# A change to a kernel

A Trainium2 kernel in raw Bass for eight cores. Each change is traced through the code before it is run; then its result is given, and at the end why.

## The inputs

From the reference program:

~~~python
kernel_name = 'mk_seq_postln_d1_jaxref_2048_57afba'
def setup_inputs(seed: int = 0):
    np.random.seed(seed)
    _w = jnp.asarray
    def _L0_attn_setup():
        import jax, jax.numpy as jnp
        import numpy as np
        B, SQ, H = (2, 2048, 2048)
        NH = 16
        HN = H // NH
        key = jax.random.key(seed)
        ks = jax.random.split(key, 6)
        query = jax.random.normal(ks[0], (B, SQ, H), dtype=jnp.float32)
        k_in = jax.random.normal(ks[1], (B, SQ, H), dtype=jnp.float32)
        v_in = jax.random.normal(ks[2], (B, SQ, H), dtype=jnp.float32)
        Wqkv = jax.random.normal(ks[3], (3 * H, H), dtype=jnp.float32) * (1.0 / np.sqrt(H))
        Wproj = jax.random.normal(ks[4], (H, H), dtype=jnp.float32) * (1.0 / np.sqrt(H))
        bproj = jnp.zeros((H,), dtype=jnp.float32)
        return {'query': query, 'key': k_in, 'value': v_in, 'Wqkv': Wqkv, 'Wproj': Wproj, 'bproj': bproj}
    _L0_attn_in = _L0_attn_setup()
    def _L0_ffn_setup():
        import jax, jax.numpy as jnp
        import numpy as np
        _FP4_LUT = jnp.array([0.0, 0.5, 1.0, 1.5, 2.0, 3.0, 4.0, 6.0, -0.0, -0.5, -1.0, -1.5, -2.0, -3.0, -4.0, -6.0], dtype=jnp.float32)
        GROUP_SIZE = 128
        EPS = 1e-06
        def _dequant_fp4(packed_i32, scales_f16, group_size):
            out_f, in_p = packed_i32.shape
            w = packed_i32.astype(jnp.uint32)
            shifts = jnp.arange(8, dtype=jnp.uint32) * 4
            nib = w[:, :, None] >> shifts & jnp.uint32(15)
            vals = _FP4_LUT[nib.astype(jnp.int32)].reshape(out_f, in_p * 8)
            s = scales_f16.astype(jnp.float32).T
            s_full = jnp.repeat(s, group_size, axis=1)
            return vals * s_full
        key = jax.random.key(seed)
        k1, k2, k3, k4, k5 = jax.random.split(key, 5)
        B, S, H, I = (4, 2048, 2048, 5632)
        x = jax.random.normal(k1, (B, S, H), dtype=jnp.float32)
        gate_up_packed = jax.random.randint(k2, (2 * I, H // 8), 0, 2147483647, dtype=jnp.int32)
        gate_up_scales = jax.random.uniform(k3, (H // GROUP_SIZE, 2 * I), dtype=jnp.float32).astype(jnp.float16)
        down_packed = jax.random.randint(k4, (H, I // 8), 0, 2147483647, dtype=jnp.int32)
        down_scales = jax.random.uniform(k5, (I // GROUP_SIZE, H), dtype=jnp.float32).astype(jnp.float16)
        return {'x': x, 'gate_up_packed': gate_up_packed, 'gate_up_scales': gate_up_scales, 'down_packed': down_packed, 'down_scales': down_scales}
    _L0_ffn_in = _L0_ffn_setup()
    _d = {
        "L0_attn_query": _L0_attn_in["query"],
        "L0_attn_key": _L0_attn_in["key"],
        "L0_attn_value": _L0_attn_in["value"],
        "L0_attn_Wqkv": _L0_attn_in["Wqkv"],
        "L0_attn_Wproj": _L0_attn_in["Wproj"],
        "L0_attn_bproj": _L0_attn_in["bproj"],
        "L0_ffn_gate_up_packed": _L0_ffn_in["gate_up_packed"],
        "L0_ffn_gate_up_scales": _L0_ffn_in["gate_up_scales"],
        "L0_ffn_down_packed": _L0_ffn_in["down_packed"],
        "L0_ffn_down_scales": _L0_ffn_in["down_scales"],
    }
    _x0 = _d["L0_attn_query"]
    _d["L0_attn_query"] = jax.random.normal(jax.random.fold_in(jax.random.key(seed), 1), (4, 4096, 2048), dtype=_x0.dtype)
    del _x0
    return _d
~~~

## The kernel

This version passes the check below. Parts that the changes do not touch are left out, as marked.

~~~python
import collections
import math
import numpy as np
import concourse.bass as bass
import concourse.mybir as mybir
from concourse.bass_utils import run_bass_kernel_spmd
F32 = mybir.dt.float32
F16 = mybir.dt.float16
BF16 = mybir.dt.bfloat16
I32 = mybir.dt.int32
U16 = mybir.dt.uint16
AF = mybir.ActivationFunctionType
AX = mybir.AxisListType
ALU = mybir.AluOpType
B, SQ, H, NH, HN, I = 4, 4096, 2048, 16, 128, 5632
TOK = SQ // 2
HC = H // 128
NORM = 1.0 / math.sqrt(HN)
SLOTS = 8
STEPS = 128
CHUNKS = 8
GROUPS = 40
GROUP_UNITS = 32
STEP_UNITS = 10
QBLOCKS = STEPS // 16
# ... lines 26 to 33 stand in the diff
PAIR_BANKS = (0, 2, 6, 4)
def group_offset(ch):
    return 6 * ch if ch <= 4 else 24 + 4 * (ch - 4)
def group_kinds(ch):
    return ("K0", "K1", "V0", "V1", "Q0", "Q1") if ch < 4 else ("K0", "K1", "V0", "V1")
def step_of(n):
    s, i = divmod(n, STEPS)
# ... lines 41 to 46 stand in the diff
def groups_done(n):
    if n < 0:
        return GROUPS
    s, i = divmod(n, STEPS)
# ... lines 51 to 53 left out
def weights_stored(u):
    return 16 * sum(1 if v < GU_OPS else 2 for v in range(u % 2, u + 1, 2))
# ... lines 56 to 58 left out
def res_slot(r):
    return 3 if r == TILES - 1 else r % 3
def down_base(ch, oc):
    return (ch * 4 + oc) * 14
# ... lines 63 to 76 stand in the diff
def pool_sems(nc, tag):
    return {**{n: nc.alloc_semaphore(tag + n) for n in POOL_ONE},
            **{n: several(nc, tag + n, k) for n, k in POOL_SEVERAL.items()}}
# ... lines 80 to 85 left out
class Mem:
    def __init__(self, nc):
        def dram(name, shape, dt, kind="Internal"):
            return nc.dram_tensor(name, shape, dt, kind=kind).ap()
        ein = "ExternalInput"
        self.d_x = dram("xc", [B, CHUNKS, 128, HC, 512], F32, ein)
        self.d_xrows = dram("xrows", [TOK, H], F32, ein)
# ... lines 93 to 99 stand in the diff
        self.d_dsc = dram("dsc", [2 * DN_UT, 128, 1024], F16, ein)
        self.d_out = dram("out", [TOK, H], F32, "ExternalOutput")
        self.d_ctx = dram("ctx_scr", [TOK, H], BF16)
        self.d_wgu = dram("wgu_scr", [GU_OPS, 128, 4096], BF16)
# ... lines 104 to 114 stand in the diff
        self.statY = [at(c0 + 544 + 96 * j, f"statY{j}", [128, 4, 6], F32) for j in range(4)]
        self.aggY = [at(c0 + 928 + 32 * j, f"aggY{j}", [128, 2], F32) for j in range(4)]
        self.msY = [at(c0 + 1056 + 32 * j, f"msY{j}", [128, 2], F32) for j in range(4)]
        self.rmsY = [at(c0 + 1184 + 32 * j, f"rmsY{j}", [128, 1], F32) for j in range(4)]
        self.aggF = [at(c0 + 1312 + 32 * j, f"aggF{j}", [128, 2], F32) for j in range(4)]
        self.rstdF = [at(c0 + 1440 + 32 * j, f"rstdF{j}", [128, 1], F32) for j in range(4)]
        r1 = 18112
# ... lines 122 to 129 stand in the diff
        r3 = r2 + 41088
        r4 = r3 + 41088
        r5 = r4 + 32768
        self.K = [at(r, f"K{j}", [128, 2, SQ], BF16) for j, r in enumerate((r2, r3))]
        self.V = [at(r + 16384, f"V{j}", [128, 32, 2, 129], BF16) for j, r in enumerate((r2, r3))]
        self.Q = [at(r + 32896, f"Q{j}", [128, 2, TOK], BF16) for j, r in enumerate((r2, r3))]
        self.xr = [at(r2 + 8192 * j, f"xr{j}", [128, H], F32) for j in range(2)]
        self.r1 = at(r2 + 16384, "r1", [128, H], F32)
        self.h1f = [at(r2 + 24576 + 8192 * j, f"h1f{j}", [128, H], F32) for j in range(2)]
        self.y = [at(r2 + 8192 * j, f"y{j}", [128, H], F32) for j in range(4)]
        self.wgu = [at(r3 + 8192 * j, f"wgu{j}", [128, 4, 4, 256], BF16) for j in range(WGU_RING)]
        self.pk = [at(r4 + 2048 * j, f"pk{j}", [128, 512], I32) for j in range(2)]
        self.sc = [at(r4 + 4096 + 2048 * j, f"sc{j}", [128, 1024], F16) for j in range(2)]
# ... lines 143 to 149 stand in the diff
        self.res = [at(r2 + 32768, "res0", [128, H], F32),
                    at(r3 + 32768, "res1", [128, H], F32),
                    at(r4 + 16384, "res2", [128, H], F32),
# ... lines 153 to 159 left out
        self.rcpx = at(r5 + 11648, "rcpx", [128, 4], F32)
        self.okb = at(r5 + 11680, "okb", [128, 1], BF16)
        self.flag = at(r5 + 11712, "flag", [128, 1], I32)
# ... lines 163 to 169 stand in the diff
        self.epsF = at(r5 + 10336, "epsF", [128, 1], F32)
        def psum(name, cols):
            return nc.alloc_psum_tensor(name, [128, cols], F32)
# ... lines 173 to 175 left out
    def bank(self, b):
        t, o = ((self.pS[0], b) if b < 2 else (self.pS[1], b - 2) if b < 4
                else (self.pC, b - 4) if b < 6 else (self.pJ[b - 6], 0))
        return t[:, o * 512:(o + 1) * 512]
    def weights(self, u):
        return self.bits[u % 2][:].bitcast(BF16)
def pe_projections(t, S, M, s):
    pair = s % 2
    for ch in range(CHUNKS):
        gc = s * CHUNKS + ch
        x = M.x[gc % 2]
        for k, kind in enumerate(group_kinds(ch)):
            g = s * GROUPS + group_offset(ch) + k
            out = M.bank(6 + g % 2)
            h = int(kind[1])
            if g >= 2:
                t.wait_ge(S.proj_evac, g - 1)
            if s == 0 and ch == 0 and kind == "V0":
                t.wait_ge(S.wv_in, 16)
            if s == 0 and ch == 0 and kind == "Q0":
                t.wait_ge(S.wq_in, 16)
            if s == 1 and ch == 0 and kind == "K0":
                t.wait_ge(S.w1_in, 48)
            if kind[0] == "V":
                for tt in range(2):
                    for hc in range(HC):
                        mm = t.matmul(out[:, tt * 256:(tt + 1) * 256],
                                      x[:, hc, (2 * h + tt) * 128:(2 * h + tt + 1) * 128],
                                      M.wq[:, pair, 1, hc, :],
                                      start=(hc == 0), stop=(hc == HC - 1), skip_group_check=True)
                        if tt == 1 and hc == HC - 1:
                            mm.then_inc(S.proj_done, 1)
                        yield 1
            else:
                part = 0 if kind[0] == "K" else 2
                for hc in range(HC):
                    if kind == "K0" and hc % 4 == 0:
                        t.wait_ge(S.x_in[(gc % 2) * 4 + hc // 4], 16 * (gc // 2 + 1))
                        if s == 0 and ch == 0:
                            t.wait_ge(S.wk_in[hc // 4], 16)
                    mm = t.matmul(out, M.wq[:, pair, part, hc, h * 128:(h + 1) * 128],
                                  x[:, hc, :], start=(hc == 0), stop=(hc == HC - 1))
                    if hc == HC - 1:
                        mm.then_inc(S.proj_done, 1)
# ... lines 220 to 225 stand in the diff
                i = ((2 * s + l) * 16 + qt) * 8 + kc
                if i >= 2:
                    t.wait_ge(S.max_read, i - 1)
# ... lines 229 to 233 left out
def pe_flag(t, S, M):
    t.wait_ge(S.ok_done, 1)
    t.matmul(M.bank(4)[:, 0:1], M.ones[:], M.okb[:], start=True, stop=True).then_inc(S.ok_sum, 1)
def pe_scores(t, S, M, n, exact):
    s, l, qc, p = step_of(n)
    if l == 0 and qc == 0 and p % 2 == 0:
        t.wait_ge(S.proj_evac, s * GROUPS + group_offset(p // 2 + 1))
    if n >= 2:
        t.wait_ge(S.exp_done, n - 1)
    for h in range(2):
        kt = 2 * p + h
        mm = t.matmul(M.pS[n % 2][:, h * 512:(h + 1) * 512],
                      M.K[s % 2][:, l, kt * 128:(kt + 1) * 128],
                      M.Q[s % 2][:, l, qc * 512:(qc + 1) * 512], start=True, stop=not exact)
        if exact:
            mm = t.matmul(M.pS[n % 2][:, h * 512:(h + 1) * 512], M.ones[0:3, :],
                          M.nrow[:, l, qc * 512:(qc + 1) * 512], start=False, stop=True)
    mm.then_inc(S.scores_done, 1)
def pe_context(t, S, M, n):
    s, l, qc, p = step_of(n)
    t.wait_ge(S.exp_done, n + 1)
    if n == 0:
        t.wait_ge(S.consts, 1)
    if p == 0 and n >= 16:
        t.wait_ge(S.ctx_evac, n // 16)
    for h in range(2):
        for qt in range(4):
            o = (qt // 2) * 512 + (qt % 2) * 129
            mm = t.matmul(M.pC[:, o:o + 129],
                          M.P[n % 3][:, h * 512 + qt * 128:h * 512 + (qt + 1) * 128],
                          M.V[s % 2][:, 2 * p + h, l, :],
                          start=(p == 0 and h == 0 and qt % 2 == 0),
# ... lines 266 to 315 stand in the diff
    if op == 0:
        t.wait_ge(S.h1t_in[ch % 2], 64 * (ch // 2 + 1))
    if op >= 4:
        t.wait_ge(S.h_done, kc - 3)
# ... lines 320 to 330 stand in the diff
                      start=(kt == 0), stop=(kt == HC - 1))
    mm.then_inc(S.gate_done, 1)
    for kt in range(HC):
        mm = t.matmul(M.bank(b + 1), w[:, kt % 4, kt // 4, 128:256], M.h1T[ch % 2][:, :, kt, :],
                      start=(kt == 0), stop=(kt == HC - 1))
    mm.then_inc(S.up_done, 1)
def pe_down(t, S, M, ch, oc):
    for ut in range(DN_UT):
        du = (ch * 4 + oc) * DN_UT + ut
        t.wait_ge(S.wd_in[du % WD_RING], 16 * (du // WD_RING + 1))
        if oc == 0:
            if ut == 0:
                t.wait_ge(S.h_done, GU_OPS * ch + 42)
            t.wait_ge(S.h_done, GU_OPS * ch + 4 * ut + 4)
# ... lines 345 to 348 left out
        for tt in range(4):
            for j in range(4):
                mm = t.matmul(M.bank((oc % 2) * 4 + tt),
# ... lines 352 to 354 left out
            if ut == DN_UT - 1 or tt == 3:
                mm.then_inc(S.down_done, 1)
def pe_down_last(t, S, M):
    first = (4 * FCH - 1) * DN_UT
    t.wait_ge(S.y_evac, 16 * (FCH - 1) + 8)
    for tt in range(4):
        for ut in range(DN_UT):
            du = first + ut
            if tt == 0 and ut < WD_RING:
                t.wait_ge(S.wd_in[du % WD_RING], 16 * (du // WD_RING + 1))
            elif tt == 0:
                t.wait_ge(S.wdx_in[ut - WD_RING], 16)
            w = M.wd[du % WD_RING] if ut < WD_RING else M.wdx[ut - WD_RING]
            for j in range(4):
                mm = t.matmul(M.bank(4 + tt), M.hffnT[:, 4 * ut + j, tt * 128:(tt + 1) * 128],
                              w[:, j, :], start=(ut == 0 and j == 0),
                              stop=(ut == DN_UT - 1 and j == 3))
        mm.then_inc(S.down_done, 1)
def pe_program(t, S, M, exact):
    for _ in pe_projections(t, S, M, 0):
        pass
    for s in range(SLOTS):
        if exact:
            pe_row_max(t, S, M, s)
        if exact or s == 0:
# ... lines 380 to 414 stand in the diff
def act_proj_evac(a, S, M, g):
    s, k = divmod(g, GROUPS)
    ch = 0
# ... lines 418 to 422 left out
    if s >= 2 and k == 0:
        a.wait_ge(S.pv_done, (s - 1) * STEPS)
    bank = M.bank(6 + g % 2)
    if kind[0] == "V":
        kt = 4 * ch + 2 * h
        out = M.V[s % 2][:, kt:kt + 2, :, 0:128]
        bank = bank.rearrange("p (t l d) -> p t l d", t=2, l=2)
    else:
        out = (M.K if kind[0] == "K" else M.Q)[s % 2][:, h, ch * 512:(ch + 1) * 512]
    a.copy(out=out, in_=bank).then_inc(S.proj_evac, 1)
def act_exp(a, S, M, n):
    a.wait_ge(S.scores_done, n + 1)
    if n >= 3:
# ... lines 436 to 460 stand in the diff
        a.wait_ge(S.h_done, kc - 1)
    a.activation(out=M.sg[kc % 2][:], in_=M.bank(PAIR_BANKS[kc % 4]), func=AF.Silu, bias=0.0,
                 scale=2.0 ** 14).then_inc(S.silu_done, 1)
def act_y_evac(a, S, M, ch, oc):
    for tt in range(4):
        last = ch == FCH - 1 and oc == 3
        a.wait_ge(S.down_done, down_base(ch, oc) + (1 if last else DN_UT) + tt)
        if oc == 0 and ch >= 1:
            a.wait_ge(S.f_part, 8 * (ch - 1) + 2 * tt + 1)
        a.copy(out=M.y[tt][:, oc * 512:(oc + 1) * 512],
               in_=M.bank((oc % 2) * 4 + tt)).then_inc(S.y_evac, 1)
def act_program(a, S, M, exact):
    a.wait_ge(S.consts, 1)
    g = 0
# ... lines 475 to 500 stand in the diff
    v.wait_ge(S.pk_in[u % 2], 32 * (u // 2 + 1))
    if u >= 2:
        v.wait_ge(S.wt_stored[u % 2], weights_stored(u - 2))
    pk = M.pk[u % 2][:]
    bits = M.bits[u % 2]
    for j in range(4):
# ... lines 507 to 510 left out
        mm = v.tensor_scalar(out=M.sgn[:, j * 512:(j + 1) * 512], in0=pk,
                             scalar1=12 - 4 * j, scalar2=0x80008000 - (1 << 32),
                             op0=ALU.logical_shift_left, op1=ALU.bitwise_and)
    mm.then_inc(S.deq_part, 1)
# ... lines 515 to 522 left out
def dve_ctx_evac(v, S, M, c):
    v.wait_ge(S.pv_done, 16 * (c + 1))
    ctx = M.pC[:].rearrange("p (b k) -> p b k", b=2)[:, :, 0:258]
    ctx = ctx.rearrange("p b (t d) -> p b t d", t=2)
    v.reciprocal(out=M.rcp[:, c], in_=ctx[:, :, :, 128]).then_inc(S.rcp_done, 1)
    if c >= 2:
        v.wait_ge(S.ctx_stored[c % 2], 16 * (c // 2))
    v.wait_ge(S.rcp_done, c + 1)
    v.tensor_tensor(out=M.ctxg[c % 2][:].rearrange("p (b t) d -> p b t d", b=2),
                    in0=ctx[:, :, :, 0:128],
                    in1=M.rcp[:, c].unsqueeze(3).to_broadcast([128, 2, 2, 128]),
                    op=ALU.mult).then_inc(S.ctx_evac, 1)
def dve_row_max(v, S, M, s):
    if s >= 1:
        v.wait_ge(S.nrow_out, 96 * s)
    for l in range(2):
        for qt in range(16):
            i = (2 * s + l) * 16 + qt
            q = M.nmq[:, l, qt, :]
            if i >= 1:
                v.wait_ge(S.nm_done, i)
            for kc in range(8):
                v.wait_ge(S.max_scores, 8 * i + kc + 1)
                v.tensor_reduce(out=M.mx[:, kc:kc + 1], in_=M.bank(6 + (8 * i + kc) % 2),
                                axis=AX.X, op=ALU.max).then_inc(S.max_read, 1)
            v.wait_ge(S.max_read, 8 * i + 8)
            v.tensor_reduce(out=M.nm[:, 0:1], in_=M.mx[:], axis=AX.X, op=ALU.max,
                            negate=True).then_inc(S.max_step, 1)
            v.wait_ge(S.max_step, 5 * i + 1)
            v.tensor_copy(out=q[:, 0:1], in_=M.nm[:, 0:1]).then_inc(S.max_step, 1)
            v.wait_ge(S.max_step, 5 * i + 2)
            v.tensor_tensor(out=M.nm[:, 1:2], in0=M.nm[:, 0:1], in1=q[:, 0:1],
                            op=ALU.subtract).then_inc(S.max_step, 1)
            v.wait_ge(S.max_step, 5 * i + 3)
            v.tensor_copy(out=q[:, 1:2], in_=M.nm[:, 1:2]).then_inc(S.max_step, 1)
            v.wait_ge(S.max_step, 5 * i + 4)
            v.tensor_tensor(out=M.nm[:, 2:3], in0=M.nm[:, 1:2], in1=q[:, 1:2],
                            op=ALU.subtract).then_inc(S.max_step, 1)
            v.wait_ge(S.max_step, 5 * i + 5)
            v.tensor_copy(out=q[:, 2:3], in_=M.nm[:, 2:3]).then_inc(S.nm_done, 1)
def dve_check(v, S, M):
    rcp = M.rcp[:].rearrange("p c a b -> p (c a b)")
    v.wait_ge(S.rcp_done, SLOTS * QBLOCKS)
    v.tensor_reduce(out=M.rcpx[:, 0:1], in_=rcp, axis=AX.X, op=ALU.max).then_inc(S.ok_part, 1)
    v.tensor_reduce(out=M.rcpx[:, 1:2], in_=rcp, axis=AX.X, op=ALU.min).then_inc(S.ok_part, 1)
    v.wait_ge(S.ok_part, 2)
    v.tensor_scalar(out=M.rcpx[:, 2:3], in0=M.rcpx[:, 0:1], scalar1=1e20, scalar2=None,
                    op0=ALU.is_le).then_inc(S.ok_part, 1)
# ... lines 571 to 590 stand in the diff
        v.wait_ge(S.h1_stored[tile % 2], 16 * (tile // 2))
        v.wait_ge(S.h1b_done, tile - 1)
    v.wait_ge(S.b_rstd, tile + 1)
    v.tensor_scalar(out=M.h1f[tile % 2][:], in0=M.r1[:], scalar1=M.aggB[tile % 2][:, 0:1],
                    scalar2=M.rstdB[tile % 2][:], op0=ALU.subtract,
                    op1=ALU.mult).then_inc(S.h1_done, 1)
def dve_h(v, S, M, kc):
    v.wait_ge(S.silu_done, kc + 1)
    v.wait_ge(S.up_done, kc + 1)
    v.tensor_tensor(out=M.hffnT[:, kc % GU_OPS, :], in0=M.sg[kc % 2][:],
                    in1=M.bank(PAIR_BANKS[kc % 4] + 1), op=ALU.mult).then_inc(S.h_done, 1)
def dve_y_stats(v, S, M, ch, oc):
    if ch >= 1 and oc == 0:
        v.wait_ge(S.f_var, 4 * ch)
    for tt in range(4):
        v.wait_ge(S.y_evac, 16 * ch + 4 * oc + tt + 1)
        bn = v.bn_stats(out=M.statY[tt][:, oc, :], in_=M.y[tt][:, oc * 512:(oc + 1) * 512])
    if oc == 3:
        bn.then_inc(S.y_stat, 1)
def dve_finish(v, S, M, ch):
# ... lines 611 to 613 left out
    for tt in range(4):
# ... lines 615 to 624 left out
    for tt in range(5):
        r = 4 * ch + tt
        if tt < 4:
# ... lines 628 to 634 left out
            for oc in range(4):
                bn = v.bn_stats(out=M.statY[tt][:, oc, :],
# ... lines 637 to 649 left out
def dve_finish_last(v, S, M):
    for tt in range(4):
# ... lines 652 to 654 left out
        v.bn_stats(out=M.statY[tt][:, 3, :],
                   in_=M.y[tt][:, 1536:2048]).then_inc(S.y_stat, 1)
# ... lines 657 to 664 left out
        v.tensor_tensor(out=M.msY[tt][:, 1:2], in0=M.msY[tt][:, 0:1], in1=M.aggY[tt][:, 1:2],
                        op=ALU.add).then_inc(S.y_ms, 1)
        v.wait_ge(S.y_rms, r + 1)
        v.wait_ge(S.res_in[res_slot(r)], 16 if r == TILES - 1 else 16 * (r // 3 + 1))
        v.scalar_tensor_tensor(out=buf[:], in0=M.y[tt][:], scalar=M.rmsY[tt][:], in1=buf[:],
                               op0=ALU.mult, op1=ALU.add).then_inc(S.f_part, 1)
        v.wait_ge(S.f_part, 2 * r + 1)
        for oc in range(4):
            bn = v.bn_stats(out=M.statY[tt][:, oc, :], in_=buf[:, oc * 512:(oc + 1) * 512])
        bn.then_inc(S.f_part, 1)
# ... lines 675 to 678 left out
        for half in range(2):
            cols = slice(1024 * half, 1024 * (half + 1))
# ... lines 681 to 684 left out
                out.then_inc(S.out_done, 1)
def dve_program(v, S, M, exact):
    for j in range(2):
# ... lines 688 to 704 stand in the diff
    finish = iter(())
    for ch in range(FCH):
        for op in range(GU_OPS):
            dve_h(v, S, M, ch * GU_OPS + op)
            next(finish, None)
        for oc in range(4 if ch + 1 < FCH else 3):
# ... lines 711 to 714 left out
def pool_x(g, S, M, gc, q):
    if gc >= 2 and q == 0:
        s, ch = divmod(gc - 2, CHUNKS)
        g.wait_ge(S.proj_done, s * GROUPS + group_offset(ch + 1))
    w, ch = divmod(gc, CHUNKS)
    w //= 2
    g.dma_start(out=M.x[gc % 2][:, 4 * q:4 * q + 4, :],
                in_=M.d_x[w, ch, :, 4 * q:4 * q + 4, :]).then_inc(S.x_in[(gc % 2) * 4 + q], 16)
def pool_bias(g, S, M, tile):
    g.wait_ge(S.xr_in[tile % 2], 16 * (tile // 2 + 1))
    g.tensor_tensor(out=M.xr[tile % 2][:], in0=M.xr[tile % 2][:], in1=M.bias[:],
                    op=ALU.add).then_inc(S.xrb_done, 1)
def pool_rstd_b(g, S, M, tile):
    g.wait_ge(S.b_var, tile + 1)
    if tile >= 2:
        g.wait_ge(S.h1_done, tile - 1)
    if tile >= 1:
        g.wait_ge(S.b_rstd, tile)
    g.tensor_scalar(out=M.epsB[:], in0=M.aggB[tile % 2][:, 1:2], scalar1=1e-5, scalar2=None,
                    op0=ALU.add).then_inc(S.b_eps, 1)
# ... lines 735 to 748 left out
def pool_rstd_f(g, S, M, r):
# ... lines 750 to 754 left out
    g.tensor_scalar(out=M.epsF[:], in0=M.aggF[r % 4][:, 1:2], scalar1=1e-5, scalar2=None,
                    op0=ALU.add).then_inc(S.f_eps, 1)
# ... lines 757 to 759 left out
def pool_res_load(g, S, M, r):
    if r == TILES - 1:
        g.wait_ge(S.up_done, FCH * GU_OPS - 3)
    elif r >= 3:
        g.wait_ge(S.out_stored[r % 3], 16 * (r // 3))
    g.dma_start(out=M.res[res_slot(r)][:],
                in_=M.d_h1[r * 128:(r + 1) * 128, :]).then_inc(S.res_in[res_slot(r)], 16)
def pool_out_store(g, S, M, r):
    g.wait_ge(S.out_done, r + 1)
    g.dma_start(out=M.d_out[r * 128:(r + 1) * 128, :],
                in_=M.res[r % 3][:]).then_inc(S.out_stored[r % 3], 16)
    if r + 3 < TILES - 1:
        pool_res_load(g, S, M, r + 3)
def pool_program(g, S, M, exact):
    for q in range(4):
        g.dma_start(out=M.wq[:, 0, 0, 4 * q:4 * q + 4, :],
                    in_=M.d_wqkv[0, 0, :, 4 * q:4 * q + 4, :]).then_inc(S.wk_in[q], 16)
        pool_x(g, S, M, 0, q)
    g.dma_start(out=M.wq[:, 0, 1, :, :], in_=M.d_wqkv[0, 1]).then_inc(S.wv_in, 16)
    g.dma_start(out=M.wq[:, 0, 2, :, :], in_=M.d_wqkv[0, 2]).then_inc(S.wq_in, 16)
    for gc in range(1, SLOTS * CHUNKS):
        for q in range(4):
            pool_x(g, S, M, gc, q)
# ... lines 783 to 802 stand in the diff
        g.wait_ge(S.h1_stored[j], 16 * (TILES // 2))
    g.wait_ge(S.h1b_done, TILES)
    for r in range(3):
        pool_res_load(g, S, M, r)
    for ch in range(FCH - 1):
        for tt in range(4):
            pool_rms(g, S, M, 4 * ch + tt)
        for tt in range(5):
# ... lines 811 to 822 left out
    g.wait_ge(S.out_done, TILES + 1)
    g.dma_start(out=M.d_out[r * 128:(r + 1) * 128, 1024:2048],
                in_=M.res[3][:, 1024:2048]).then_inc(S.out_stored[3], 16)
    for r in range(TILES - 4, TILES - 1):
        g.wait_ge(S.out_stored[r % 3], 16 * (r // 3 + 1))
    g.wait_ge(S.out_stored[3], 16)
# ... lines 829 to 835 left out
def sp_weights(y, S, M, u):
    y.wait_ge(S.deq_done, u + 1)
    if u < GU_OPS:
        y.dma_start(out=M.d_wgu[u], in_=M.weights(u)).then_inc(S.wt_stored[u % 2], 16)
    else:
        ut, half = divmod(u - GU_OPS, 2)
        w = M.weights(u).rearrange("p (j k) -> p j k", j=4)
        for oo in range(2):
            y.dma_start(out=M.d_wdn[2 * half + oo, ut],
                        in_=w[:, :, oo * 512:(oo + 1) * 512]).then_inc(S.wt_stored[u % 2], 16)
    if u + 2 < DEQ_UNITS:
        sp_codes(y, S, M, u + 2)
def sp_ctx_store(y, S, M, c):
    s, l, qc, _ = step_of(16 * c)
    n2 = head_column(s, l)
    y.wait_ge(S.ctx_evac, c + 1)
    y.dma_start(out=M.d_ctx[qc * 512:(qc + 1) * 512, n2 * 128:(n2 + 1) * 128]
                .rearrange("(q p) d -> p q d", p=128),
                in_=M.ctxg[c % 2][:]).then_inc(S.ctx_stored[c % 2], 16)
def sp_row_max(y, S, M, s):
    y.wait_ge(S.nm_done, 32 * (s + 1))
    for part in range(3):
        for l in range(2):
            y.dma_start(out=M.d_nrow[part, l].rearrange("(t p) -> p t", p=128),
                        in_=M.nmq[:, l, :, part],
                        allow_slow_non_contiguous=True).then_inc(S.nrow_out, 16)
    y.wait_ge(S.nrow_out, 96 * (s + 1))
    if s >= 1:
        y.wait_ge(S.exp_done, STEPS * s)
    y.dma_start(out=M.nrow[:], in_=M.d_nrow).then_inc(S.nrow_in, 16)
# ... lines 866 to 893 stand in the diff
    y.dma_start(out=M.wgu[kc % WGU_RING][:].rearrange("p j u o -> p (j u o)"),
                in_=M.d_wgu[kc % GU_OPS]).then_inc(S.wgu_in[kc % WGU_RING], 16)
def sp_wd_load(y, S, M, du):
    if du >= WD_RING:
        oc, ut = divmod(du - WD_RING, DN_UT)
        y.wait_ge(S.down_done, 14 * oc + (ut + 1 if ut < DN_UT - 1 else 14))
    elif du == 0:
        y.wait_ge(S.oc_done, 4 * TILES)
    oc, ut = divmod(du % (4 * DN_UT), DN_UT)
    y.dma_start(out=M.wd[du % WD_RING][:], in_=M.d_wdn[oc, ut]).then_inc(S.wd_in[du % WD_RING], 16)
def sp_program(y, S, M, exact):
    if not exact:
# ... lines 906 to 944 stand in the diff
            if kc < FCH * GU_OPS:
                sp_wgu_load(y, S, M, kc)
            if op == 10 and ch + 1 < FCH:
# ... lines 948 to 951 left out
            if op == 34 and ch == FCH - 1:
                y.wait_ge(S.up_done, (FCH - 1) * GU_OPS)
                for j in range(2):
                    y.dma_start(out=M.wdx[j][:],
                                in_=M.d_wdn[3, WD_RING + j]).then_inc(S.wdx_in[j], 16)
# ... lines 957 to 961 left out
    y.wait_ge(S.out_done, TILES)
# ... lines 963 to 972 left out
    M = Mem(nc)
    S, S2, clear = make_sems(nc)
# ... lines 975 to 1015 left out
def host_inputs(inputs):
# ... lines 1017 to 1031 left out
    gss = spread_scales(gus).transpose(2, 0, 1)
    gsc = gate_up(gss.reshape(2, 11, 128, 4, 4, 128))
    def down(rows):
        return np.ascontiguousarray(rows.transpose(2, 0, 3, 1).reshape(2 * DN_UT, 128, 1024))
# ... lines 1036 to 1042 stand in the diff
        heads = wqkv[a::4]
        wc = heads.reshape(2, 2, 3, 128, HC, 128)[:, :, [1, 2, 0]].transpose(0, 2, 5, 4, 1, 3)
        in_maps.append({
            "xc": x_half[half],
            "xrows": np.ascontiguousarray(x[a, half * TOK:(half + 1) * TOK, :]),
# ... lines 1048 to 1054 stand in the diff
            "dsc": dsc,
        })
    return in_maps
# ... lines 1058 to 1066 left out
~~~

## The check

Each version is built for the chip and then run in the instruction-level simulator with its race detector on. The run must end, and the outputs must be finite and agree with the reference within bounds. A version can fail by a data race, a semaphore race, a deadlock, NaN or inf, wrong values, a read of memory that it has not written, or a refusal by the build. The simulator fills memory that was never written with NaN and refuses most reads of bytes that still belong to an earlier tile.

## Change 1, to the kernel above

~~~diff
--- before.py
+++ after.py
@@ -26,8 +26,10 @@
 GU_OPS = I // 128
 DN_UT = I // 512
 DEQ_UNITS = GU_OPS + 2 * DN_UT
-DEQ_TWICE = DEQ_UNITS - 7 * QBLOCKS
+DEQ_TWICE = 13
 TILES = TOK // 128
+OC_FIRST = 38
+CTXT_RING = 4
 FCH = 4
 WGU_RING = 4
 WD_RING = 9
@@ -41,6 +43,8 @@
     if s < SLOTS - 1:
         return s, i // 64, (i // 16) % 4, i % 16
     return s, (i // 16) % 2, i // 32, i % 16
+def oc_groups_done(i):
+    return max(0, STEP_UNITS * (i + 1 - OC_FIRST) // GROUP_UNITS)
 def head_column(s, l):
     w, p = divmod(s, 2)
     return w * 4 + 2 * p + l
@@ -63,14 +67,13 @@
 ONE = """
     consts proj_done proj_evac scores_done exp_done pv_done rcp_done ctx_evac deq_part deq_done
     max_scores max_read max_step nm_done nrow_out nrow_in ok_part ok_done ok_sum flag_done
-    xrb_done t_done t_evac oc_done oc_evac b_stat b_var b_eps b_rstd h1_done h1b_done ht_done ht_evac
+    xrb_done oc_done oc_evac b_stat b_var b_eps b_rstd h1_done h1b_done
     gate_done up_done silu_done h_done down_done y_evac y_stat y_ms y_eps y_rms f_part f_var f_eps
     f_rstd out_done out_half
 """.split()
-SEVERAL = {"ctx_stored": 2, "pk_in": 2, "wt_stored": 2, "ctxt_in": 2, "xr_in": 2, "h1_stored": 2,
-           "ht_stored": 2, "h1t_in": 2, "wgu_in": WGU_RING, "wd_in": WD_RING, "wdx_in": 2}
-POOL_ONE = "ident_in bias_in wv_in wq_in w1_in".split()
-POOL_SEVERAL = {"x_in": 8, "wk_in": 4, "wp_in": 4, "res_in": 4, "out_stored": 4}
+SEVERAL = {"ctx_stored": 2, "pk_in": 2, "wt_stored": 2, "ctxt_in": CTXT_RING, "xr_in": 2, "h1b_stored": 2, "h1t_in": 2, "wgu_in": WGU_RING, "wd_in": WD_RING, "wdx_in": 2}
+POOL_ONE = "bias_in wv_in wq_in w1_in".split()
+POOL_SEVERAL = {"x_in": 8, "wk_in": 4, "wp_in": 4, "h1_stored": 2, "res_in": 4, "out_stored": 4}
 Sems = collections.namedtuple("Sems", [*ONE, *SEVERAL, *POOL_ONE, *POOL_SEVERAL])
 def several(nc, name, k):
     return tuple(nc.alloc_semaphore(f"{name}{j}") for j in range(k))
@@ -93,7 +96,6 @@
         self.d_wqkv = dram("wqkvc", [2, 3, 128, HC, 256], F32, ein)
         self.d_wp = dram("wpc", [4, 128, HC, 512], F32, ein)
         self.d_bias = dram("bproj", [1, H], F32, ein)
-        self.d_ident = dram("ident", [128, 128], F32, ein)
         self.d_gpk = dram("gpk", [GU_OPS, 128, 1024], U16, ein)
         self.d_gsc = dram("gsc", [GU_OPS, 128, 1024], F16, ein)
         self.d_dpk = dram("dpk", [2 * DN_UT, 128, 1024], U16, ein)
@@ -104,11 +106,10 @@
         self.d_wdn = dram("wdn_scr", [4, DN_UT, 128, 4, 512], BF16)
         self.d_nrow = dram("nrow_scr", [3, 2, TOK], BF16)
         self.d_h1 = dram("h1_scr", [TOK, H], F32)
-        self.d_h1T = dram("h1T_scr", [TILES, 128, H], BF16)
+        self.d_h1b = dram("h1b_scr", [TOK, H], BF16)
         def at(offset, name, shape, dt):
             return nc.alloc_sbuf_tensor_at(name, shape, dt, offset=offset)
         c0 = 16512
-        self.ident = at(c0, "ident_bf", [128, 128], BF16)
         self.statB = at(c0 + 320, "statB", [128, 4, 6], F32)
         self.aggB = [at(c0 + 416 + 32 * j, f"aggB{j}", [128, 2], F32) for j in range(2)]
         self.rstdB = [at(c0 + 480 + 32 * j, f"rstdB{j}", [128, 1], F32) for j in range(2)]
@@ -122,8 +123,8 @@
         self.wq = at(r1, "wq", [128, 2, 3, HC, 256], BF16)
         self.x = [at(r1 + 49152 + 16384 * j, f"x{j}", [128, HC, 512], BF16) for j in range(2)]
         self.wp = at(r1, "wp", [128, HC, H], BF16)
-        self.ctx_t = [at(r1 + 65536 + 4096 * j, f"ctx_t{j}", [128, H], BF16) for j in range(2)]
-        self.ctxT = [at(r1 + 73728 + 4096 * j, f"ctxT{j}", [128, HC, 128], BF16) for j in range(2)]
+        self.ctxT = [at(r1 + 65536 + 4096 * j, f"ctxT{j}", [128, HC, 128], BF16)
+                     for j in range(CTXT_RING)]
         self.hffnT = at(r1, "hffnT", [128, GU_OPS, 512], BF16)
         self.wd = [at(r1 + 45056 + 4096 * j, f"wd{j}", [128, 4, 512], BF16) for j in range(WD_RING)]
         r2 = r1 + 81920
@@ -143,7 +144,6 @@
         self.bits = [at(r4 + 8192 + 8192 * j, f"bits{j}", [128, 2048], I32) for j in range(2)]
         self.sgn = at(r4 + 24576, "sgn", [128, 2048], I32)
         self.h1b = [at(r4 + 4096 * j, f"h1b{j}", [128, H], BF16) for j in range(2)]
-        self.hTst = [at(r4 + 8192 + 4096 * j, f"hTst{j}", [128, HC, 128], BF16) for j in range(2)]
         self.bias = at(r4 + 16384, "bias", [128, H], F32)
         self.h1T = [at(r4 + 24576, "h1T0", [128, 4, HC, 128], BF16),
                     at(r4, "h1T1", [128, 4, HC, 128], BF16)]
@@ -163,7 +163,7 @@
         self.mx = at(r5 + 11744, "mx", [128, 8], F32)
         self.nm = at(r5 + 11776, "nm", [128, 4], F32)
         self.nmq = at(r5 + 11808, "nmq", [128, 2, 16, 3], BF16)
-        self.nrow = at(r4, "nrow", [3, 2, TOK], BF16)
+        self.nrow = at(r4 + 8192, "nrow", [3, 2, TOK], BF16)
         self.powB = at(r5 + 10240, "powB", [128, 1], F32)
         self.epsB = at(r5 + 10272, "epsB", [128, 1], F32)
         self.epsY = at(r5 + 10304, "epsY", [128, 1], F32)
@@ -220,6 +220,7 @@
                     yield 2
 def pe_row_max(t, S, M, s):
     t.wait_ge(S.proj_evac, GROUPS * (s + 1))
+    t.wait_ge(S.consts, 1)
     for l in range(2):
         for qt in range(16):
             for kc in range(8):
@@ -266,50 +267,25 @@
                           stop=(p == 15 and h == 1),
                           skip_group_check=True)
     mm.then_inc(S.pv_done, 1)
-def pe_ctx_transpose(t, S, M, tile):
-    t.wait_ge(S.ctxt_in[tile % 2], 16 * (tile // 2 + 1))
-    if tile == 0:
-        t.wait_ge(S.ident_in, 16)
-    for b in range(2):
-        if tile == 0:
-            t.wait_ge(S.proj_evac, SLOTS * GROUPS)
-        else:
-            t.wait_ge(S.t_evac, 2 * (tile - 1) + b + 1)
-        out = M.bank(6 + b).bitcast(BF16)
-        for g in range(8):
-            mm = t.transpose(out[:, g * 128:(g + 1) * 128],
-                             M.ctx_t[tile % 2][:, (b * 8 + g) * 128:(b * 8 + g + 1) * 128],
-                             M.ident[:])
-        mm.then_inc(S.t_done, 1)
-def pe_out_proj(t, S, M, tile, oc):
-    if tile == 0:
-        t.wait_ge(S.wp_in[oc], 16)
-        t.wait_ge(S.exp_done, SLOTS * STEPS)
-    else:
-        t.wait_ge(S.oc_evac, 4 * (tile - 1) + oc + 1)
-    if oc == 0:
-        t.wait_ge(S.t_evac, 2 * tile + 2)
-    for hc in range(HC):
-        mm = t.matmul(M.bank(oc), M.ctxT[tile % 2][:, hc, :],
-                      M.wp[:, hc, oc * 512:(oc + 1) * 512],
-                      start=(hc == 0), stop=(hc == HC - 1))
-    mm.then_inc(S.oc_done, 1)
-def pe_h1_transpose(t, S, M, tile, exact):
-    t.wait_ge(S.h1b_done, tile + 1)
-    if tile == 0 and not exact:
-        t.wait_ge(S.flag_done, 1)
-    for b in range(2):
-        if tile == 0:
-            t.wait_ge(S.ctx_evac, SLOTS * QBLOCKS)
-        else:
-            t.wait_ge(S.ht_evac, 2 * (tile - 1) + b + 1)
-        out = M.bank(4 + b).bitcast(BF16)
-        for g in range(8):
-            ut, j = divmod(b * 8 + g, 4)
-            mm = t.transpose(out[:, g * 128:(g + 1) * 128],
-                             M.h1b[tile % 2][:, 512 * ut + j:512 * (ut + 1):4], M.ident[:])
-        mm.then_inc(S.ht_done, 1)
-def pe_gate_up(t, S, M, ch, op):
+def pe_out_proj(t, S, M):
+    for tile in range(TILES):
+        t.wait_ge(S.ctxt_in[tile % CTXT_RING], 16 * (tile // CTXT_RING + 1))
+        for oc in range(4):
+            q = 4 * tile + oc
+            if q < 2:
+                t.wait_ge(S.proj_evac, SLOTS * GROUPS)
+            else:
+                t.wait_ge(S.oc_evac, q - 1)
+            if tile == 0:
+                t.wait_ge(S.wp_in[oc], 16)
+            for hc in range(HC):
+                mm = t.matmul(M.bank(6 + q % 2), M.ctxT[tile % CTXT_RING][:, hc, :],
+                              M.wp[:, hc, oc * 512:(oc + 1) * 512],
+                              start=(hc == 0), stop=(hc == HC - 1))
+                if hc == HC - 1:
+                    mm.then_inc(S.oc_done, 1)
+                yield 2
+def pe_gate_up(t, S, M, ch, op, exact):
     kc = ch * GU_OPS + op
     b = PAIR_BANKS[kc % 4]
     t.wait_ge(S.wgu_in[kc % WGU_RING], 16 * (kc // WGU_RING + 1))
@@ -320,11 +296,13 @@
     elif ch >= 1:
         t.wait_ge(S.y_evac, 16 * (ch - 1) + (12 if op < 2 else 16))
     elif op == 0:
+        t.wait_ge(S.exp_done, SLOTS * STEPS)
+    elif op == 2:
         t.wait_ge(S.oc_evac, 4 * TILES)
-    elif op == 2:
-        t.wait_ge(S.t_evac, 2 * TILES)
     elif op == 3:
-        t.wait_ge(S.ht_evac, 2 * TILES)
+        t.wait_ge(S.ctx_evac, SLOTS * QBLOCKS)
+        if not exact:
+            t.wait_ge(S.flag_done, 1)
     w = M.wgu[kc % WGU_RING]
     for kt in range(HC):
         mm = t.matmul(M.bank(b), w[:, kt % 4, kt // 4, 0:128], M.h1T[ch % 2][:, :, kt, :],
@@ -380,35 +358,22 @@
             pe_scores(t, S, M, s * STEPS, exact)
             pe_scores(t, S, M, s * STEPS + 1, exact)
         ahead = (s + 1) * STEPS if exact else SLOTS * STEPS
-        proj = pe_projections(t, S, M, s + 1) if s + 1 < SLOTS else iter(())
+        last = s == SLOTS - 1
+        fill = pe_out_proj(t, S, M) if last else pe_projections(t, S, M, s + 1)
         spent = 0
         for i in range(STEPS):
             n = s * STEPS + i
             if n + 2 < ahead:
                 pe_scores(t, S, M, n + 2, exact)
-            while spent < STEP_UNITS * (i + 1):
-                cost = next(proj, None)
-                if cost is None:
-                    break
-                spent += cost
+            while spent < STEP_UNITS * (i + 1 - (OC_FIRST if last else 0)):
+                spent += next(fill)
             pe_context(t, S, M, n)
-    pe_ctx_transpose(t, S, M, 0)
-    for tile in range(TILES):
-        pe_out_proj(t, S, M, tile, 0)
-        pe_out_proj(t, S, M, tile, 1)
-        if tile == 0 and not exact:
+    for k, _ in enumerate(fill):
+        if k == 31 and not exact:
             pe_flag(t, S, M)
-        if tile + 1 < TILES:
-            pe_ctx_transpose(t, S, M, tile + 1)
-        pe_out_proj(t, S, M, tile, 2)
-        pe_out_proj(t, S, M, tile, 3)
-        if tile >= 1:
-            pe_h1_transpose(t, S, M, tile - 1, exact)
     for ch in range(FCH):
         for op in range(GU_OPS):
-            pe_gate_up(t, S, M, ch, op)
-            if ch == 0 and op == 1:
-                pe_h1_transpose(t, S, M, TILES - 1, exact)
+            pe_gate_up(t, S, M, ch, op, exact)
         for oc in range(4 if ch + 1 < FCH else 3):
             pe_down(t, S, M, ch, oc)
     pe_down_last(t, S, M)
@@ -436,25 +401,16 @@
         a.wait_ge(S.pv_done, n - 2)
     a.activation(out=M.P[n % 3][:], in_=M.pS[n % 2][:], func=AF.Exp, bias=0.0,
                  scale=NORM).then_inc(S.exp_done, 1)
-def act_ctx_transposed(a, S, M, tile):
-    for b in range(2):
-        a.wait_ge(S.t_done, 2 * tile + b + 1)
-        a.copy(out=M.ctxT[tile % 2][:, b * 8:(b + 1) * 8, :],
-               in_=M.bank(6 + b).bitcast(BF16).rearrange("p (g o) -> p g o", o=128)
-               ).then_inc(S.t_evac, 1)
 def act_h1_cast(a, S, M, tile):
     a.wait_ge(S.h1_done, tile + 1)
     if tile >= 2:
-        a.wait_ge(S.ht_done, 2 * (tile - 1))
-    a.copy(out=M.h1b[tile % 2][:], in_=M.h1f[tile % 2][:]).then_inc(S.h1b_done, 1)
-def act_h1_transposed(a, S, M, tile):
-    if tile >= 2:
-        a.wait_ge(S.ht_stored[tile % 2], 16 * (tile // 2))
-    for b in range(2):
-        a.wait_ge(S.ht_done, 2 * tile + b + 1)
-        a.copy(out=M.hTst[tile % 2][:, b * 8:(b + 1) * 8, :],
-               in_=M.bank(4 + b).bitcast(BF16).rearrange("p (g o) -> p g o", o=128)
-               ).then_inc(S.ht_evac, 1)
+        a.wait_ge(S.h1b_stored[tile % 2], 16 * (tile // 2))
+    a.copy(out=M.h1b[tile % 2][:].rearrange("t (u j p) -> t u j p", u=4, j=4),
+           in_=M.h1f[tile % 2][:].rearrange("t (u p j) -> t u j p", u=4, j=4)
+           ).then_inc(S.h1b_done, 1)
+    a.wait_ge(S.h1b_done, tile + 1)
+    a.dma_start(out=M.d_h1b[tile * 128:(tile + 1) * 128, :],
+                in_=M.h1b[tile % 2][:]).then_inc(S.h1b_stored[tile % 2], 16)
 def act_silu(a, S, M, kc):
     a.wait_ge(S.gate_done, kc + 1)
     if kc >= 2:
@@ -475,26 +431,22 @@
     while g < GROUPS:
         act_proj_evac(a, S, M, g)
         g += 1
+    tile = 0
     for n in range(SLOTS * STEPS):
         act_exp(a, S, M, n)
         last = n % STEPS == STEPS - 1
         while g < groups_done(n if exact and last else n - 1):
             act_proj_evac(a, S, M, g)
             g += 1
-    act_ctx_transposed(a, S, M, 0)
-    for tile in range(TILES):
-        if tile >= 1:
-            act_h1_cast(a, S, M, tile - 1)
-        if tile + 1 < TILES:
-            act_ctx_transposed(a, S, M, tile + 1)
-        if tile >= 1:
-            act_h1_transposed(a, S, M, tile - 1)
-    act_h1_cast(a, S, M, TILES - 1)
+        if n >= (SLOTS - 1) * STEPS and 4 * (tile + 1) <= oc_groups_done(n % STEPS - 5):
+            act_h1_cast(a, S, M, tile)
+            tile += 1
+    while tile < TILES:
+        act_h1_cast(a, S, M, tile)
+        tile += 1
     for ch in range(FCH):
         for op in range(GU_OPS):
             act_silu(a, S, M, ch * GU_OPS + op)
-            if ch == 0 and op == 1:
-                act_h1_transposed(a, S, M, TILES - 1)
         for oc in range(4):
             act_y_evac(a, S, M, ch, oc)
 def dve_dequant(v, S, M, u):
@@ -571,20 +523,22 @@
     v.wait_ge(S.ok_part, 3)
     v.tensor_scalar(out=M.okb[:], in0=M.rcpx[:, 1:2], scalar1=1e-20, scalar2=M.rcpx[:, 2:3],
                     op0=ALU.is_ge, op1=ALU.mult).then_inc(S.ok_done, 1)
-def dve_post_norm(v, S, M, tile):
-    v.wait_ge(S.xrb_done, tile + 1)
-    if tile >= 1:
-        v.wait_ge(S.b_var, tile)
-        v.wait_ge(S.h1_done, tile)
-    for oc in range(4):
-        cols = slice(oc * 512, (oc + 1) * 512)
-        v.wait_ge(S.oc_done, 4 * tile + oc + 1)
-        v.tensor_tensor(out=M.r1[:, cols], in0=M.bank(oc), in1=M.xr[tile % 2][:, cols],
-                        op=ALU.add).then_inc(S.oc_evac, 1)
-        v.wait_ge(S.oc_evac, 4 * tile + oc + 1)
-        bn = v.bn_stats(out=M.statB[:, oc, :], in_=M.r1[:, cols])
-    bn.then_inc(S.b_stat, 1)
-    v.wait_ge(S.b_stat, tile + 1)
+def dve_post_norm(v, S, M, q):
+    tile, oc = divmod(q, 4)
+    if oc == 0:
+        v.wait_ge(S.xrb_done, tile + 1)
+        if tile >= 1:
+            v.wait_ge(S.b_var, tile)
+            v.wait_ge(S.h1_done, tile)
+    cols = slice(oc * 512, (oc + 1) * 512)
+    v.wait_ge(S.oc_done, q + 1)
+    v.tensor_tensor(out=M.r1[:, cols], in0=M.bank(6 + q % 2), in1=M.xr[tile % 2][:, cols],
+                    op=ALU.add).then_inc(S.oc_evac, 1)
+    v.wait_ge(S.oc_evac, q + 1)
+    v.bn_stats(out=M.statB[:, oc, :], in_=M.r1[:, cols]).then_inc(S.b_stat, 1)
+    if oc < 3:
+        return
+    v.wait_ge(S.b_stat, q + 1)
     v.bn_aggr(out=M.aggB[tile % 2][:],
               in_=M.statB[:].rearrange("p a b -> p (a b)")).then_inc(S.b_var, 1)
     if tile >= 2:
@@ -688,17 +642,29 @@
         v.memset(M.V[j][:, :, :, 128:129], 1.0)
     v.memset(M.ones[:], 1.0)
     v.memset(M.powB[:], -0.5).then_inc(S.consts, 1)
-    for c in range(SLOTS * QBLOCKS):
+    for c in range(SLOTS * QBLOCKS - QBLOCKS):
         if exact and c % QBLOCKS == 0:
             dve_row_max(v, S, M, c // QBLOCKS)
         dve_ctx_evac(v, S, M, c)
         for u in () if exact else dequant_units(c):
             dve_dequant(v, S, M, u)
+    if exact:
+        dve_row_max(v, S, M, SLOTS - 1)
+    q = 0
+    for i in range(STEPS):
+        if i % 16 == 15:
+            dve_ctx_evac(v, S, M, (SLOTS - 1) * QBLOCKS + i // 16)
+        while q < oc_groups_done(i):
+            dve_post_norm(v, S, M, q)
+            q += 1
     if not exact:
         dve_check(v, S, M)
-    for tile in range(TILES):
-        dve_post_norm(v, S, M, tile)
-        if tile == 0 and not exact:
+    flagged = exact
+    while q < 4 * TILES:
+        dve_post_norm(v, S, M, q)
+        q += 1
+        if q % 4 == 0 and not flagged:
+            flagged = True
             v.wait_ge(S.ok_sum, 1)
             v.tensor_scalar(out=M.flag[:], in0=M.bank(4)[:, 0:1], scalar1=127.5, scalar2=None,
                             op0=ALU.is_lt).then_inc(S.flag_done, 1)
@@ -783,20 +749,21 @@
         if 2 <= gc <= 4:
             g.dma_start(out=M.wq[:, 1, gc - 2, :, :],
                         in_=M.d_wqkv[1, gc - 2]).then_inc(S.w1_in, 16)
-        if gc == CHUNKS:
-            g.dma_start(out=M.ident[:], in_=M.d_ident).then_inc(S.ident_in, 16)
+    for j in () if exact else range(2):
+        g.wait_ge(S.wt_stored[j], weights_stored(DEQ_UNITS - 2 + j))
+    g.dma_start(out=M.bias[:], in_=M.d_bias.to_broadcast([128, H])).then_inc(S.bias_in, 16)
     g.wait_ge(S.proj_done, SLOTS * GROUPS)
     for oc in range(4):
         g.dma_start(out=M.wp[:, :, oc * 512:(oc + 1) * 512],
                     in_=M.d_wp[oc]).then_inc(S.wp_in[oc], 16)
-    for j in () if exact else range(2):
-        g.wait_ge(S.wt_stored[j], weights_stored(DEQ_UNITS - 2 + j))
-    g.dma_start(out=M.bias[:], in_=M.d_bias.to_broadcast([128, H])).then_inc(S.bias_in, 16)
     g.wait_ge(S.bias_in, 16)
     pool_bias(g, S, M, 0)
     pool_bias(g, S, M, 1)
     for tile in range(TILES):
         pool_rstd_b(g, S, M, tile)
+        g.wait_ge(S.h1_done, tile + 1)
+        g.dma_start(out=M.d_h1[tile * 128:(tile + 1) * 128, :],
+                    in_=M.h1f[tile % 2][:]).then_inc(S.h1_stored[tile % 2], 16)
         if tile + 2 < TILES:
             pool_bias(g, S, M, tile + 2)
     for j in range(2):
@@ -866,28 +833,26 @@
 def sp_ctx_load(y, S, M, tile):
     for j in range(2):
         y.wait_ge(S.ctx_stored[j], 16 * (29 + tile // 4))
-    if tile >= 2:
-        y.wait_ge(S.t_done, 2 * (tile - 1))
-    y.dma_start(out=M.ctx_t[tile % 2][:],
-                in_=M.d_ctx[tile * 128:(tile + 1) * 128, :]).then_inc(S.ctxt_in[tile % 2], 16)
+    if tile >= CTXT_RING:
+        y.wait_ge(S.oc_done, 4 * (tile - CTXT_RING + 1))
+    y.dma_start_transpose(out=M.ctxT[tile % CTXT_RING][:],
+                          in_=M.d_ctx[tile * 128:(tile + 1) * 128, :]
+                          ).then_inc(S.ctxt_in[tile % CTXT_RING], 16)
 def sp_xr_load(y, S, M, tile):
     if tile >= 2:
         y.wait_ge(S.oc_evac, 4 * (tile - 1))
     y.dma_start(out=M.xr[tile % 2][:],
                 in_=M.d_xrows[tile * 128:(tile + 1) * 128, :]).then_inc(S.xr_in[tile % 2], 16)
-def sp_h1t_store(y, S, M, tile):
-    y.wait_ge(S.ht_evac, 2 * tile + 2)
-    y.dma_start(out=M.d_h1T[tile],
-                in_=M.hTst[tile % 2][:].rearrange("p k t -> p (k t)")
-                ).then_inc(S.ht_stored[tile % 2], 16)
 def sp_h1t_load(y, S, M, ch):
     if ch >= 2:
         y.wait_ge(S.up_done, GU_OPS * (ch - 1))
     for j in range(2):
-        y.wait_ge(S.ht_stored[j], 32 if ch == 0 else 16 * (TILES // 2))
+        y.wait_ge(S.h1b_stored[j], 32 if ch == 0 else 16 * (TILES // 2))
     for tt in range(4):
-        y.dma_start(out=M.h1T[ch % 2][:, tt, :, :].rearrange("p k t -> p (k t)"),
-                    in_=M.d_h1T[4 * ch + tt]).then_inc(S.h1t_in[ch % 2], 16)
+        tile = 4 * ch + tt
+        y.dma_start_transpose(out=M.h1T[ch % 2][:, tt, :, :],
+                              in_=M.d_h1b[tile * 128:(tile + 1) * 128, :]
+                              ).then_inc(S.h1t_in[ch % 2], 16)
 def sp_wgu_load(y, S, M, kc):
     if kc >= WGU_RING:
         y.wait_ge(S.up_done, kc - WGU_RING + 1)
@@ -906,39 +871,45 @@
         y.wait_ge(S.proj_done, group_offset(7))
         sp_codes(y, S, M, 0)
         sp_codes(y, S, M, 1)
-    for c in range(SLOTS * QBLOCKS):
+    for c in range(SLOTS * QBLOCKS - QBLOCKS):
         if exact and c % QBLOCKS == 0:
             sp_row_max(y, S, M, c // QBLOCKS)
         sp_ctx_store(y, S, M, c)
         for u in () if exact else dequant_units(c):
             sp_weights(y, S, M, u)
-        if c == 58:
-            y.wait_ge(S.pv_done, 7 * STEPS)
-            sp_xr_load(y, S, M, 0)
-            sp_xr_load(y, S, M, 1)
-        if c == 60:
+    if exact:
+        sp_row_max(y, S, M, SLOTS - 1)
+    y.wait_ge(S.pv_done, (SLOTS - 1) * STEPS)
+    sp_xr_load(y, S, M, 0)
+    sp_xr_load(y, S, M, 1)
+    xr = ctxt = 0
+    for i in range(STEPS):
+        if i % 16 == 15:
+            sp_ctx_store(y, S, M, (SLOTS - 1) * QBLOCKS + i // 16)
+        if i == OC_FIRST - 3:
             y.wait_ge(S.proj_done, SLOTS * GROUPS)
-            sp_ctx_load(y, S, M, 0)
-            sp_ctx_load(y, S, M, 1)
+            while ctxt < CTXT_RING:
+                sp_ctx_load(y, S, M, ctxt)
+                ctxt += 1
+        if 4 * (xr + 1) <= oc_groups_done(i - 2):
+            sp_xr_load(y, S, M, xr + 2)
+            xr += 1
+        while ctxt - CTXT_RING < xr and 32 * (ctxt // 4 + 1) <= i:
+            sp_ctx_load(y, S, M, ctxt)
+            ctxt += 1
     y.wait_ge(S.pv_done, SLOTS * STEPS)
     for kc in range(WGU_RING):
         sp_wgu_load(y, S, M, kc)
-    sp_ctx_load(y, S, M, 2)
-    for tile in range(TILES):
-        if tile + 3 < TILES:
-            sp_ctx_load(y, S, M, tile + 3)
-        if tile + 2 < TILES:
-            sp_xr_load(y, S, M, tile + 2)
-        y.wait_ge(S.h1_done, tile + 1)
-        y.dma_start(out=M.d_h1[tile * 128:(tile + 1) * 128, :],
-                    in_=M.h1f[tile % 2][:]).then_inc(S.h1_stored[tile % 2], 16)
-        if tile >= 1:
-            sp_h1t_store(y, S, M, tile - 1)
-        if tile == 6:
-            for j in range(2):
-                y.wait_ge(S.ctx_stored[j], 16 * (SLOTS * QBLOCKS // 2))
+    for j in range(2):
+        y.wait_ge(S.ctx_stored[j], 16 * (SLOTS * QBLOCKS // 2))
+    while xr + 2 < TILES:
+        if xr == TILES // 2:
             sp_h1t_load(y, S, M, 0)
-    sp_h1t_store(y, S, M, TILES - 1)
+        while ctxt < TILES and ctxt - CTXT_RING <= xr:
+            sp_ctx_load(y, S, M, ctxt)
+            ctxt += 1
+        sp_xr_load(y, S, M, xr + 2)
+        xr += 1
     for ch in range(FCH):
         for op in range(GU_OPS):
             kc = ch * GU_OPS + op + WGU_RING
@@ -1036,7 +1007,6 @@
     dpk = down(dnp.reshape(2, 1024, DN_UT, 128))
     dss = spread_scales(dns).transpose(2, 0, 1)
     dsc = down(dss.reshape(2, 1024, DN_UT, 128))
-    ident = np.eye(128, dtype=np.float32)
     in_maps = []
     for c in range(8):
         a, half = divmod(c, 2)
@@ -1048,7 +1018,6 @@
             "wqkvc": np.ascontiguousarray(wc.reshape(2, 3, 128, HC, 256)),
             "wpc": wpc,
             "bproj": bproj,
-            "ident": ident,
             "gpk": gpk,
             "gsc": gsc,
             "dpk": dpk,
~~~

### Trace

**1. Inventory of the diff.**
- Constants: `DEQ_TWICE` 10→13, `OC_FIRST`=38, `CTXT_RING`=4, new `oc_groups_done`.
- Semaphores: the transpose semaphores and `ident_in` go; `ctxt_in` becomes 4, `h1b_stored` is new, `h1_stored` moves to the Pool set.
- Memory: ident, `ctx_t`, `hTst` and `d_h1T` go; `ctxT` becomes four slots at r1+65536; `d_h1b` is new; `nrow` moves to r4+8192.
- PE: transposes go; `pe_out_proj` becomes a generator on banks 6/7, filled into slot 7; `pe_gate_up` waits change; `pe_row_max` waits for `consts`.
- ACT: a permuting cast plus its own store, spread over slot 7.
- DVE: `dve_post_norm` per quarter tile, in slot 7; the flag comes later.
- Pool: bias load earlier; h1 stores move here.
- SP: DMA transposes replace loads; slot 7 schedule is new.

**2. Dequant count.** 13 double trips and 40 single ones give 66 = 44+22 units, ending at c=52, inside the shortened 56-trip loop. `dequant_units` is left out. The old code called it for c=56..63 with nothing left to do, so it stops somewhere; whether by unit or by c is not shown.

**3. Generator exhaustion.** `spent += next(fill)` has no default. A projection slot has 40 groups × 32 = 1280 units, and the last bound is 10·128 = 1280. The final yield lands exactly there, with every matmul already issued. In slot 7 the bound is 10·90 = 900 of 64·32 = 2048. No StopIteration.

**4. Banks 6/7.** q=0 and 1 wait `proj_evac` 320 (8×40). q≥2 waits `oc_evac, q - 1`, so q−2 has left that bank. Scores hold banks 0–3 and context holds 4–5. In gate/up, op 0 (banks 0,1) waits `exp_done` 1024, which also covers op 1; op 2 (6,7) waits `oc_evac` 64; op 3 (4,5) waits `ctx_evac` 64 and `flag_done`. Every pair is covered.

**5. Can the flag deadlock?** After slot 7 PE has issued 450 matmuls: 28 groups and two matmuls of q=28. At `k == 31` it has issued 482, two into q=30. Starting q=30 needs `oc_evac` 29. DVE's loop ends at `oc_groups_done(127)` = 900//32 = 28, then runs `dve_check`, then q=28. So `ok_done` is reachable without q=29 or later. DVE waits `ok_sum` only at q=32, and PE can finish q=30 and 31 after the flag matmul. That matmul uses bank 4 while q=30 accumulates in bank 6. No cycle.

**6. Slot 7 interleaving.** At i=38 PE starts q=0. Before that, SP at i=35 loads `ctxT` 0..3 after `ctx_stored` ≥ 16·29 each. Slot 7 alternates l, so c=56 and 57 finish qc 0, and SP stored c=57 at i=31.
For tile 4 the load needs i≥64; c=59 was stored at i=63. PE needs tile 4 at q=16, about i=89.
Tile 8 needs i≥96. At i=127 `oc_groups_done(125)` = 27, so xr ends at 6 and ctxt at 10; tiles 0–7 have their xr rows, enough for q≤28.
PE's last start, q=28, waits for q=26, which DVE takes at i=124, before the `dve_ctx_evac` at 127. That order leaves no cycle.

**7. Tail of SP.** xr=6: load ctxt 10 (`oc_done` 28), then xr row 8 (`oc_evac` 28). xr=7: ctxt 11 (`oc_done` 32), row 9. xr=8: the h1T load, then ctxt 12. xr=11 loads ctxt 15; xr=13 loads row 15. All 16 arrive.

**8. ACT and Pool links.** ACT casts a tile when `oc_groups_done(i - 5)` reaches it, so DVE was due five steps earlier. DVE's `h1b_done, tile - 1` refers to the cast of tile−2, issued some 20 steps before. Pool runs rstd, waits `h1_done`, stores, then does bias tile+2; that row's load follows `oc_evac` 4(tile+1), about ten steps before DVE needs the next rstd. `h1_stored` for tile−2 is already on its way. No cycle found.

**9. SBUF overlaps.** `ctxT` covers x[1] (r1+65536 to r1+81920); SP waits `proj_done` 320. wp waits the same on Pool. Rows, r1 and h1f lie over K[0]/V[0]/Q[0] (slot 6), and SP waits `pv_done` 896; DVE follows through `xrb_done`. Bias covers bits[1], and both `wt_stored` waits stand before it. h1b (r4 to r4+8192) covers pk and sc, and the same chain closes it. In the exact pass nrow would have met h1b; at r4+8192, 8192 bytes long, it ends at r4+16384, where bias starts.

**10. Does the h1T0 load hit live bytes?** It spans r4+24576 to r5+8192, over layouts partly left out. SP has waited `pv_done` 1024 and all `ctx_stored`. The suspicion is rcp, still read by `dve_check`. At xr=8 SP has already issued row 9, which waited `oc_evac` 32; DVE evacuates q=31 after `dve_check`. Closed wherever rcp lies.

**11. Layout.** Old block (ut,j) put column 512ut+4p+j on partition p. The cast writes that column at 512u+128j+p, and transposing 128-column blocks puts kt=4u+j on p. `w[:, kt % 4, kt // 4]` agrees. ctxT[p,hc,t] matches wp. The Trainium skill's DMA page asks of a transpose an SP or ACT issuer, a 2-byte dtype, an SBUF destination and partitions in multiples of 16: all met. It also warns that two transposing streams in flight corrupt each other; both uses are on SP, and ACT's store is plain.

**12. DRAM and counters.** d_h1b tiles 0–3 are covered by `h1b_stored` ≥ 32 on both parities, later chunks by 128. One store per parity is in flight, because the cast waits 16·(tile//2). `ctxt_in` reuse waits `oc_done` of the old occupant. `b_stat` now counts quarters, and its wait is `q + 1`; statB reuse waits `b_var`. The flag's PE write to bank 4 follows `ok_done`, later on DVE than c=63's evacuation.

**13. h1f against y.** y[3] sits on h1f[0] at r2+24576. Tile 14's h1 store now runs on Pool, and ACT later writes y[3] after `down_done`. Among the printed lines only Pool waits `h1_stored[0]` to 128, and ACT does not depend on that for chunk 0. The old SP store had no printed wait either. SP's lines after `op == 10` and four lines of `pe_down` are left out; a wait there under the same name would still serve. If the old order came only from the SP queue, this would be a race. It stays open.

**14. Weighing.** No deadlock, layout fault or bank conflict follows from the printed lines. Step 13 is the main risk, a possible data race resting on unseen lines; the unseen dequant stop is smaller. The riskiest new access that closes is the h1T0 transpose into r5, closed by `y.wait_ge(S.oc_evac, 4 * (tile - 1))` for row 9 together with the `pv_done` and `ctx_stored` waits. The forecast is a pass, with a race as the alternative.

Verdict before the run: it passes the check (chance of passing: 66 in 100).

### Result

The version failed with a data race.

~~~text
RaceCondition: Single-core race (core 0)
WRITE(y3_104) without proper synchronization with prior op READ(h1f0_99) that updates h1_stored0 to 128, but this WRITE only waited on h1_stored0 >= 112. The prior op is SDMA packets on SWDGE queue 0 (qPoolDynamic) engines 0,1,2,3,4,5,6,7,8,9,10,11,12,13,14,15 (#284 on engine 0).
Prior Instruction I-90392 :  PL DMACopy out=[dt.float32@h1_scr_set+3670016:[[2048, 128], [1, 2048]]] in=[dt.float32@h1f0_99_set:[[2048, 128], [1, 2048]]] queue=qPoolDynamic mode=Copy oob_is_err=True cce_op=AluOpType.bypass single_packet=False ant_dge_precooked=False  update:S[h1_stored0]+=16
Current Instruction I-6406 : ACT TensorCopy out=[dt.float32@y3_104_set:[[2048, 128], [1, 512]]] in=[dt.float32@pS1_set+512:[[1024, 128], [1, 512]]]  update:S[y_evac]++1
Prior Instruction Traceback:
  File
~~~

## Trying a fix

Step 13's open race. `WRITE(y3_104)` is `act_y_evac` with `ch` 0, `oc` 0, `tt` 3; `READ(h1f0_99)` is Pool's tile-14 store, raising `h1_stored0` to 128. The inherited 112 is DVE's tile-14 wait. ACT needs the last count before writing `y[3]`.

~~~diff
--- before.py
+++ after.py
@@ -424,4 +424,6 @@
         if oc == 0 and ch >= 1:
             a.wait_ge(S.f_part, 8 * (ch - 1) + 2 * tt + 1)
+        if ch == 0 and oc == 0 and tt == 3:
+            a.wait_ge(S.h1_stored[0], 16 * (TILES // 2))
         a.copy(out=M.y[tt][:, oc * 512:(oc + 1) * 512],
                in_=M.bank((oc % 2) * 4 + tt)).then_inc(S.y_evac, 1)
~~~

Eight even tiles give exactly 128, so the wait covers every store's read of `h1f[0]`; ACT's queue covers the later writes of `y[3]`. Pool's stores need only `h1_done` and earlier work, so no cycle appears. `y[0]` to `y[2]` lie over `xr` and `r1`, closed by `oc_evac` and `h1_done`, and `res[0]` follows Pool's own waits. A later hidden race over left-out lines is the remaining risk, and a modest one. Chance of passing: 85 in 100.

The patched version passed the check.

The run confirms that ACT's added wait for the last even store clears the race and adds no deadlock; the patched version was not run on a chip. The patch cures the fault and keeps the whole change, the stores on Pool included. It gives up only a possible overlap: the first write of `y[3]` and the ACT work queued behind it may not start before tile 14's store completes.

## Why change 1 failed

A compute write over a buffer that a DMA reads must follow that DMA's full completion count, or something that proves the read finished.

Before the change the store stood on SP. The likely cover was the later 128-partition `sp_wgu_load` DMAs on that queue, through `wgu_in`, the matmuls and `down_done`: the Trainium skill's DMA page says that a later descriptor's completion in one queue of one engine proves earlier reads finished. On Pool's queue the store has no such successor leading to ACT.

On a chip nothing orders the pair, and a late read would put y into `d_h1`. A whole chunk of gate/up lies between, so corruption is unlikely (not run).

The trace in hindsight. Step 13 found the exact pair and the missing dependence, "ACT does not depend on that for chunk 0", then left it open, and step 14 forecast a pass. It excused the gap with "The old SP store had no printed wait either". It did write "If the old order came only from the SP queue, this would be a race", but it did not check whether that queue had given the order.

The printed old code shows that it could have: the SP loop stored `d_h1` before the `sp_wgu_load` calls for kc of 4 and above, and PE waits `wgu_in` for those before the gate matmuls that lead to `down_done`. With the store on Pool, that chain no longer contains it. Following DVE's wait at tile 14 would have shown which count reached ACT.

The counts recomputed in steps 2, 3, 5, 7, 9 and 10 hold. The pair in step 13 is the only one that the detector named.

To carry over. When a DMA store moves to another issuing queue, check each later overwrite of its source buffer: later DMAs on the old queue may have been what proved the read finished. If nothing after the move proves it to the overwriting engine, that engine needs a wait for the store's full completion count, or for something else that proves the read finished, its own or one that reaches it through another engine.
